# A change to a kernel

A Trainium2 kernel in raw Bass. Each change is traced through the code before it is run; then its result is given, and at the end why.

## The inputs

From the reference program:

~~~python
kernel_name = 'mk_xattn_ffn_d2_seqx_r8_188b6d'
~~~

The reference program's inputs, by name, type and shape:

~~~text
x: float32 [4, 256, 256]
itok_BxS_13_99985: int32 [4, 256]
ctx_2048: float32 [4, 256, 256]
L0_ffn_Wq: float32 [256, 256]
L0_ffn_Wk: float32 [256, 256]
L0_ffn_Wv: float32 [256, 256]
L0_ffn_Wo: float32 [256, 256]
L0_ffn_w_ln1: float32 [256]
L0_ffn_w_ln2: float32 [256]
L0_ffn_Wr: float32 [8, 256]
L0_ffn_Wg: float32 [8, 512, 256]
L0_ffn_Wu: float32 [8, 512, 256]
L0_ffn_Wd: float32 [8, 256, 512]
L1_xattn_w: float32 [256]
L1_xattn_u: float32 [256]
L1_ffn_w1: float32 [1024, 256]
L1_ffn_w2: float32 [256, 1024]
~~~

## The kernel

This version passes the check below. Parts that the changes do not touch are left out, as marked.

~~~python
import concourse.bass as bass
from concourse import mybir
from contextlib import ExitStack
def mixed_block_kernel(nc, x, ids, ctx_t, wqkv_t, wo_t, wr_t, wexp, ln1, ln2, decay, decay_row, bonus, w1_t, w2_t, out):
    F = mybir.dt.float32
    R = mybir.dt.float32r
    BF = mybir.dt.bfloat16
    I32 = mybir.dt.int32
    U32 = mybir.dt.uint32
    ALU = mybir.AluOpType
    ACT = mybir.ActivationFunctionType
    AX = mybir.AxisListType.X
    P = 128
    D = 256
    KC = D // P
    N = x.shape[0]
    NT = N // P
    B = 4
    S = N // B
    TB = S // P
    NE_A = ctx_t.shape[1]
    H = 16
    HD = D // H
    NE = wexp.shape[0]
    INTER = 512
    IC = INTER // P
    WE = wexp.shape[2]
# ... lines 28 to 31 left out
    EPS = 1e-5
# ... lines 33 to 35 left out
    with ctx:
        base = ctx.enter_context(ExitStack())
        def sb(scope, name, shape, dt=F):
            return scope.enter_context(nc.sbuf_tensor(name, shape, dt))
        def sem(name):
            return ctx.enter_context(nc.semaphore(name))
        x_sb = sb(base, "x_sb", [P, NT, D])
        res = sb(base, "res", [P, NT, D])
        ctx_sb = sb(base, "ctx_sb", [P, KC, NE_A * D])
        h_t = sb(base, "h_t", [P, KC, N])
        wqkv = sb(base, "wqkv", [P, KC, 3 * D])
        wo = sb(base, "wo", [P, KC, D])
        wr = sb(base, "wr", [P, KC, NE])
        w1q = sb(base, "w1q", [P, KC, F1], BF)
        w2q = sb(base, "w2q", [P, FC, D], BF)
        ident = sb(base, "ident", [P, P])
# ... lines 52 to 62 left out
        ln2_row = sb(base, "ln2_row", [P, D])
# ... lines 64 to 66 left out
        t_row = sb(base, "t_row", [KC, KC, S])
        w_neg = sb(base, "w_neg", [P, KC])
        e_bias = sb(base, "e_bias", [P, KC])
        ids_sb = sb(base, "ids_sb", [P, NT], I32)
# ... lines 71 to 82 stand in the diff
        gate = sb(base, "gate", [P, 4, NT])
        sel_f = sb(base, "sel_f", [P, 2, NT])
# ... lines 85 to 104 left out
        slot_tok = sb(base, "slot_tok", [P, NSE], I32)
        wabs = sb(base, "wabs", [P, 2])
# ... lines 107 to 112 stand in the diff
        scope_p = ExitStack()
        ring_hi = sb(scope_p, "ring_hi", [P, RING * WE - H // 2 * S])
        q_pack2 = sb(scope_p, "q_pack2", [P, H // 2, S], R)
# ... lines 116 to 129 left out
        a_u = sb(scope_a, "a_u", [P, 2, D])
        a_sig = sb(scope_a, "a_sig", [P, 2, D])
        a_act = sb(scope_a, "a_act", [P, 2, D])
        a_acthi = sb(scope_a, "a_acthi", [P, 2, KC, P], R)
# ... lines 134 to 146 left out
        rden = sb(scope_b, "rden", [P, 2, H])
        if CLEAR > 0:
            clear = sb(scope_b, "clear", [P, CLEAR])
        q_pack0 = sb(scope_b, "q_pack0", [P, H // 2, S], R)
# ... lines 151 to 160 stand in the diff
        ho_t = sb(scope_e, "ho_t", [P, 2, KC, P])
        x2_n = sb(scope_e, "x2_n", [P, 2, D])
        x2_t = sb(scope_e, "x2_t", [P, 2, KC, P])
# ... lines 164 to 199 left out
        bank = [ctx.enter_context(nc.psum_tensor(f"bank{i}", [P, 512], F)) for i in range(8)]
        qk_dram = nc.dram_tensor("qk_dram", (B, 2, 2, P, KC * S), F, kind="Internal").ap()
# ... lines 202 to 210 left out
        consts = sem("consts")
# ... lines 212 to 214 left out
        stats_in = [sem(f"stats_in{i}") for i in range(5)]
        rstd_in = [sem(f"rstd_in{i}") for i in range(5)]
# ... lines 217 to 220 left out
        w_scale_in = sem("w_scale_in")
# ... lines 222 to 228 left out
        a_u_in = sem("a_u_in")
        a_sig_in = sem("a_sig_in")
        a_act_in = sem("a_act_in")
        a_tr2 = sem("a_tr2")
        a_hi2_in = sem("a_hi2_in")
        a_lo2_in = sem("a_lo2_in")
        a_down = sem("a_down")
# ... lines 236 to 240 left out
        b_xn = sem("b_xn")
# ... lines 242 to 245 left out
        b_lo = sem("b_lo")
        parts_out = [sem(f"parts_out{b}") for b in range(B)]
        pack_in = [sem(f"pack_in{b}") for b in range(B)]
        pack_ones = sem("pack_ones")
        b_v = sem("b_v")
        b_vaug = sem("b_vaug")
        s_done = sem("s_done")
        max_done = sem("max_done")
        nm_tr = sem("nm_tr")
        nm_row = sem("nm_row")
# ... lines 256 to 260 left out
        o_copied = sem("o_copied")
        ep_ot = sem("ep_ot")
        ep_h = sem("ep_h")
        ep_ht = sem("ep_ht")
        ep_htc = sem("ep_htc")
        ep_wo = sem("ep_wo")
        ep_xn = sem("ep_xn")
        ep_xt = sem("ep_xt")
        ep_xtc = sem("ep_xtc")
        ep_lg = sem("ep_lg")
        ep_lgc = sem("ep_lgc")
        x12_in = sem("x12_in")
        xn_out = [sem(f"xn_out{i}") for i in range(2)]
# ... lines 274 to 319 left out
        d_out = sem("d_out")
        out_done = [sem(f"out_done{i}") for i in range(2)]
# ... lines 322 to 354 stand in the diff
        KEY_BANK = [4, 5, 7, 3]
        EXP_BANK = [6, 2, 6, 2]
# ... lines 357 to 362 left out
        def _(sp):
            xv = x.rearrange("(i p) d -> p i d", p=P)
            sp.dma_start(x_sb[:, 0:2, :], xv[:, 0:2, :]).then_inc(in_x[0], 16)
            sp.dma_start(ctx_sb[:, :, :], ctx_t.rearrange("(k p) e f -> p k (e f)", p=P)).then_inc(in_ctx, 16)
            sp.dma_start(ids_sb[:, :], ids).then_inc(in_small, 16)
            sp.dma_start(x_sb[:, 2:NT, :], xv[:, 2:NT, :]).then_inc(in_x[1], 16)
            for dst, src in ((ln1_sb, ln1), (ln2_row, ln2.to_broadcast([P, D])), (decay_sb, decay), (w_row, decay_row), (bonus_sb, bonus)):
                sp.dma_start(dst[:, :], src).then_inc(in_small, 16)
# ... lines 371 to 380 left out
            def load_pack(b):
# ... lines 382 to 386 left out
                for qk, pack, order in ((0, q_pack, (0, 1, 0)), (1, k_pack, (0, 0, 1))):
                    for odd in range(2):
                        for c, part in enumerate(order):
                            r0 = 64 * odd + HD * c
                            src = qk_dram[b, qk, part].rearrange("(o d c) (k n) -> o d (c k) n", o=2, d=HD, k=KC)[odd]
                            sp.dma_start(pack[b][r0:r0 + HD, :, :].bitcast(F), src).then_inc(pack_in[b], 16)
            def store_parts(b):
                for qk in range(2):
                    sp.wait_ge(b_lo, 2 * b + qk + 1)
                    sp.dma_start(qk_dram[b, qk].rearrange("l p (k n) -> p l k n", k=KC),
                                 qk_parts[:, qk, :, :, :].bitcast(F)).then_inc(parts_out[b], 16)
            def store_max(b):
                sp.wait_ge(nm_row, b + 1)
                for odd in range(2):
                    r0 = 64 * odd + 3 * HD
                    sp.dma_start(q_pack[b][r0:r0 + 1, :, :].bitcast(F), negmax_t[odd:H:2, :].bitcast(F)).then_inc(nm_in[b], 16)
            def store_x2(i):
                sp.wait_ge(ep_xn, i + 1)
                sp.dma_start(xn_dram[i * P:(i + 1) * P, :], x2_n[:, i % 2, :]).then_inc(xn_out[i % 2], 16)
            store_parts(0)
            load_pack(0)
# ... lines 408 to 416 stand in the diff
            for i in range(TB):
                store_x2(i)
# ... lines 419 to 421 left out
            sp.wait_ge(st_done, 3 * H)
# ... lines 423 to 436 left out
        def _(pool):
            g = nc.gpsimd
            chain = [0]
            def link(ins):
                chain[0] += 1
                ins.then_inc(pool_chain, 1)
                pool.wait_ge(pool_chain, chain[0])
# ... lines 444 to 450 stand in the diff
                            base=0, pattern=[[-1, P]], channel_multiplier=1).then_inc(consts, 1)
            for i in range(2):
                rsqrt(0, i).then_inc(rstd_in[0], 1)
# ... lines 454 to 460 left out
            for i in range(2, NT):
                rsqrt(0, i).then_inc(rstd_in[0], 1)
# ... lines 463 to 482 left out
            pool.sem_inc(consts, 1)
            for b in range(2):
                g.memset(k_pack[b][:, :, :].bitcast(F), 1.0).then_inc(pack_ones, 1)
            pool.wait_ge(in_attn_w, 48)
            pool.wait_ge(in_small, 96)
            for k in range(KC):
                last = g.tensor_scalar(wqkv[:, k, :], wqkv[:, k, :], ln1_sb[:, k:k + 1], 1.0, ALU.mult, ALU.mult)
            last.then_inc(wqkv_scaled, 1)
            for i in range(NT):
# ... lines 492 to 504 stand in the diff
            for i in range(2):
                g.memset(v_aug[:, i, :, :, :], 1.0).then_inc(pack_ones, 1)
# ... lines 507 to 513 left out
            for m in range(NP + HP):
                if m < NP:
                    for n in (2 * m, 2 * m + 1):
                        pool.wait_ge(exp_done, n + 1)
                        diag = E_sb[:, n % E_RING, :]
                        g.affine_select(out=diag[:, 0:P], in_=diag[:, 0:P], compare_op=ALU.is_ge, fill=0.0,
                                        base=0, pattern=[[1, P]], channel_multiplier=-1)
# ... lines 521 to 531 stand in the diff
            for u in range(2):
                pool.wait_ge(xn_out[u], 16 * (NT // 2))
# ... lines 534 to 541 left out
            pool.wait_ge(stats_in[2], NT)
            for i in range(NT):
                g.tensor_tensor(x_sb[:, i, :], x_sb[:, i, :], res[:, i, :], ALU.add).then_inc(x12_in, 1)
# ... lines 545 to 595 left out
        def _(act):
# ... lines 597 to 611 left out
            def a_shares2(i):
                act.wait_ge(a_down, 2 * i + 1)
                if i >= 2:
                    act.wait_ge(a_x, i - 1)
                for e in range(2):
                    last = a.activation(a_y[:, i % 2, e, :], bank[2][:, e * D:(e + 1) * D], ACT.Copy,
                                        scale=emask[:, e, i:i + 1])
                last.then_inc(a_y01, 1)
            def b_turned(i):
                act.wait_ge(b_tr, i + 1)
                a.activation(h_t[:, :, i * P:(i + 1) * P], bank[6][:, 0:D].rearrange("p (k n) -> p k n", k=KC),
                             ACT.Copy).then_inc(b_ht, 1)
            def b_high(m):
                b, qk = m // 2, m % 2
                act.wait_ge(b_qk, m + 1)
                if b >= 1:
                    act.wait_ge(parts_out[b - 1], 32)
                a.activation(qk_parts[:, qk, 0, :, :], bank[7][:, :].rearrange("p (k n) -> p k n", k=KC),
                             ACT.Copy, scale=(HD ** -0.5 if qk == 0 else 1.0)).then_inc(b_hi, 1)
            a_first(0)
# ... lines 632 to 657 stand in the diff
                    act.wait_ge(av_done, H * (b - 1))
# ... lines 659 to 673 stand in the diff
                    for n in (2 * m, 2 * m + 1):
                        act.wait_ge(st_done, n + 1)
                        if n >= E_RING:
                            act.wait_ge(av_done, n - E_RING + 1)
# ... lines 678 to 699 stand in the diff
                act.wait_ge(m_tr, s + 1)
                if s >= 2:
                    act.wait_ge(m_u, s - 1)
                a.activation(xg_hi[:, s % 2, :, :].rearrange("p k n -> p (k n)"), bank[0][:, 0:D],
                             ACT.Copy).then_inc(m_xhi, 1)
            def m_silu(s):
                act.wait_ge(m_g, s + 1)
                a.activation(sil[:, s % 2, :], bank[1 + s % 2][:, :], ACT.Silu).then_inc(m_sil, 1)
            def m_ahigh(s):
                act.wait_ge(m_at, s + 1)
                a.activation(act_hi[:, s % 2, :, :].rearrange("p k n -> p (k n)"), bank[5][:, :],
                             ACT.Copy).then_inc(m_ahi, 1)
# ... lines 712 to 791 left out
        def _(dve):
            v = nc.vector
            chain = [0]
            def link(ins):
                chain[0] += 1
                ins.then_inc(dve_chain, 1)
                dve.wait_ge(dve_chain, chain[0])
# ... lines 799 to 801 left out
            def normalise(dst, kind, i, src, factor=None):
                return v.tensor_scalar(dst, src, mv[:, kind, i, 0:1],
                                       rs[:, kind, i:i + 1] if factor is None else factor,
                                       ALU.subtract, ALU.mult)
# ... lines 806 to 849 left out
            def a_gate(i):
                dve.wait_ge(a_sig_in, i + 1)
                if i >= 2:
                    dve.wait_ge(a_tr2, i - 1)
                v.tensor_tensor(a_act[:, i % 2, :], a_sig[:, i % 2, :], a_u[:, i % 2, :], ALU.mult)\
                    .then_inc(a_act_in, 1)
            def a_low2(i):
                dve.wait_ge(a_hi2_in, i + 1)
                v.tensor_tensor(a_actlo[:, i % 2, :, :].rearrange("p k n -> p (k n)"), bank[5][:, 0:D],
                                a_acthi[:, i % 2, :, :].rearrange("p k n -> p (k n)").bitcast(F), ALU.subtract)\
                    .then_inc(a_lo2_in, 1)
            def a_others(i):
                dve.wait_ge(a_down, 2 * (i + 1))
                dve.wait_ge(a_y01, i + 1)
                for e in range(2):
                    y = a_y[:, i % 2, e, :]
                    last = v.scalar_tensor_tensor(y, bank[3][:, e * D:(e + 1) * D], emask[:, 2 + e, i:i + 1], y,
                                                  ALU.mult, ALU.add)
                last.then_inc(a_y_in, 1)
            def b_stats(i):
                dve.wait_ge(a_x, i + 1)
# ... lines 871 to 880 stand in the diff
                v.scalar_tensor_tensor(qk_parts[:, qk, 1, :, :], bank[7][:, :].rearrange("p (k n) -> p k n", k=KC),
                                       HD ** -0.5 if qk == 0 else 1.0, qk_parts[:, qk, 0, :, :].bitcast(F),
                                       ALU.mult, ALU.subtract).then_inc(b_lo, 1)
            def quantise(step):
                j = step // 3
                raw, dst = ((w1_raw, w1q), (w2_raw, w2q))[j]
                if step % 3 == 0:
                    link(v.tensor_scalar(raw, raw, wscale[:, j:j + 1], MAGIC, ALU.mult, ALU.add))
                elif step % 3 == 1:
                    link(v.tensor_scalar(raw, raw, MAGIC + 1.0, MAGIC - 1.0, ALU.min, ALU.max))
                else:
                    last = v.tensor_scalar(dst[:, :, :].rearrange("p k n -> p (k n)"), raw, MAGIC, None, ALU.subtract)
                    if j == 1:
                        last.then_inc(w_quant, 1)
            def row_max(m):
                b, h = where(m)
# ... lines 897 to 904 stand in the diff
                        out=junk[:, m % 2, t * P:t * P + keys], in0=row_banks(b)[h % 2][:, t * P:t * P + keys],
                        in1=causal[:, 2 * P - keys:2 * P], scale=1.0, scalar=-3e38, op0=ALU.add, op1=ALU.max,
                        accum_out=negmax[:, b % 2, t, h:h + 1])
                last.then_inc(max_done, 1)
            a_low(0)
            a_low(1)
            for i in range(2, 4):
                stats(0, i, x_sb[:, i, :])
# ... lines 913 to 928 stand in the diff
                if i + 1 < NT:
# ... lines 930 to 979 stand in the diff
                piece = slice(e * WE + j * WE // W_PIECES, e * WE + (j + 1) * WE // W_PIECES)
                link(v.tensor_copy(we_hi[:, piece], we_lo[:, piece].bitcast(F)))
                low = v.tensor_tensor(we_lo[:, piece], we_lo[:, piece].bitcast(F), we_hi[:, piece].bitcast(F),
                                      ALU.subtract)
# ... lines 984 to 1004 stand in the diff
            link(last)
# ... lines 1006 to 1009 left out
            v.tensor_tensor(picked[:, 0:NT, :], onehot[:, 0, :, :], onehot[:, 1, :, :], ALU.add).then_inc(picked_in, 1)
# ... lines 1011 to 1162 left out
        def _(pe):
            t_ = nc.tensor
# ... lines 1165 to 1168 left out
            def transpose_d(dst, src, chunks=KC, idt=None):
                for k in range(chunks):
                    last = t_.transpose(dst[:, k * P:(k + 1) * P], src[:, k * P:(k + 1) * P],
                                        ident[:, :] if idt is None else idt)
                return last
# ... lines 1174 to 1193 left out
            def a_middle(i):
                pe.wait_ge(a_act_in, i + 1)
                if i >= 1:
                    pe.wait_ge(a_lo2_in, i)
                transpose_d(bank[5], a_act[:, i % 2, :]).then_inc(a_tr2, 1)
            def a_lower(i, c):
                pe.wait_ge(a_lo2_in, i + 1)
                if i >= 1:
                    pe.wait_ge(a_y01 if c == 0 else a_y_in, i)
                a_product(i, c, a_acthi, a_actlo, bank[2 + c][:, :]).then_inc(a_down, 1)
            def b_turn(i):
                pe.wait_ge(b_xn, i + 1)
                if i >= 1:
                    pe.wait_ge(b_ht, i)
                transpose_d(bank[6], xn_b[:, i % 2, :]).then_inc(b_tr, 1)
            def b_product(n):
                b, qk = n // 2, n % 2
                if n == 0:
                    pe.wait_ge(wqkv_scaled, 1)
                    pe.wait_ge(w_scale_in, 1)
                else:
                    pe.wait_ge(b_lo, n)
                pe.wait_ge(b_ht, TB * (b + 1))
                for m in range(KC):
                    for k in range(KC):
                        last = t_.matmul(bank[7][:, m * S:(m + 1) * S],
# ... lines 1220 to 1274 stand in the diff
                pe.wait_ge(max_done, H * (b + 1))
                for t in range(TB):
                    last = t_.transpose(row_banks(b)[0][0:H, t * P:(t + 1) * P], negmax[:, b % 2, t, :], ident[:, :])
                last.then_inc(nm_tr, 1)
            def heads_of(r):
                b, j = r // HP, r % HP
                return b, j, [slice(64 * odd, 64 * odd + 3 * HD) for odd in range(2)]
            def score_row_pair(r):
# ... lines 1283 to 1294 stand in the diff
                            last.then_inc(s_done, 1)
            def score_col_pair(r):
# ... lines 1297 to 1308 left out
            def weighted_values(g):
                b = 4 * g // H
# ... lines 1311 to 1319 stand in the diff
                        r = slice(32 * (n % 4), 32 * (n % 4) + 32)
                        E = E_sb[:, n % E_RING, :]
                        if half == 0:
                            t_.matmul(dst[r, 0:S], v_aug[:, b % 2, 0, h, :], E[:, 0:S], start=True, stop=False)
# ... lines 1324 to 1390 stand in the diff
            for i in range(NT):
                reps = NT - i
                last = t_.matmul(bank[1][:, (i + 1) * NE:(NT + 1) * NE].rearrange("p (i e) -> p i e", i=reps),
# ... lines 1394 to 1462 left out
            def c_keys(i):
                b, tt = i // TB, i % TB
                dst = keys_of(b)
# ... lines 1466 to 1472 left out
            def c_result(i):
# ... lines 1474 to 1480 left out
                for j, (st, now) in enumerate(((q_st, e_now), (p_st, e_v))):
                    for k in range(KC):
                        dst = bank[i % 2][:, (1 - j) * D + k * P:(1 - j) * D + (k + 1) * P]
# ... lines 1484 to 1537 left out
def kernel(**inputs):
# ... lines 1539 to 1543 left out
    P, D = 128, 256
    x = arr("x")
    wg, wu, wd = arr("L0_ffn_Wg"), arr("L0_ffn_Wu"), arr("L0_ffn_Wd")
    NE, INTER = wg.shape[0], wg.shape[1]
# ... lines 1548 to 1550 left out
    heads, hd = 16, 16
    chunk, part = np.divmod(np.arange(D), P)
    odd_dim, jj = np.divmod(part, heads // 4)
    odd, dim = np.divmod(odd_dim, hd)
# ... lines 1555 to 1583 left out
~~~

## The check

Each version is built for the chip and then run in the instruction-level simulator with its race detector on. The run must end, and the outputs must be finite and agree with the reference within bounds. A version can fail by a data race, a semaphore race, a deadlock, NaN or inf, wrong values, a read of memory that it has not written, or a refusal by the build. The simulator fills memory that was never written with NaN and refuses most reads of bytes that still belong to an earlier tile.

## Change 1, to the kernel above

~~~diff
--- before.py
+++ after.py
@@ -71,12 +71,12 @@
         ids_f = sb(base, "ids_f", [P, NT])
         ge = sb(base, "ge", [P, 3, NT])
         emask = sb(base, "emask", [P, NE_A, NT])
-        neghalf = sb(base, "neghalf", [P, 1])
+        neghalf = sb(base, "neghalf", [P, 2])
         stat6 = sb(base, "stat6", [P, 2, 6])
         mv = sb(base, "mv", [P, 5, NT, 2])
         rs = sb(base, "rs", [P, 5, NT])
         rs_tmp = sb(base, "rs_tmp", [P, 5, NT, 3])
-        rs_qkv = sb(base, "rs_qkv", [P, NT])
+        rs_b = sb(base, "rs_b", [P, NT, 2])
         logit = sb(base, "logit", [P, NT, NE])
         top8 = sb(base, "top8", [P, NT, 8])
         top8i = sb(base, "top8i", [P, NT, 8], U32)
@@ -107,6 +107,10 @@
         wmean = sb(base, "wmean", [P, 2])
         wscale = sb(base, "wscale", [P, 2])
         YB = 4
+        scope_q = ExitStack()
+        qk_parts = sb(scope_q, "qk_parts", [P, 2, 2, KC, S], R)
+        xn_b = sb(scope_q, "xn_b", [P, 2, D])
+        scope_q.close()
         yc = sb(base, "yc", [P, YB, 2, D])
         hc = sb(base, "hc", [P, 2, D])
         RING = 3
@@ -151,10 +155,6 @@
         k_pack0 = sb(scope_b, "k_pack0", [P, H // 2, S], R)
         q_pack = (q_pack0, q_pack2, q_pack1, q_pack0)
         k_pack = (k_pack0, k_pack2, k_pack1, k_pack0)
-        scope_q = ExitStack()
-        qk_parts = sb(scope_q, "qk_parts", [P, 2, 2, KC, S], R)
-        xn_b = sb(scope_q, "xn_b", [P, 2, D])
-        scope_q.close()
         scope_e = ExitStack()
         o_t = sb(scope_e, "o_t", [P, H // 4, S])
         h_tok = sb(scope_e, "h_tok", [P, 2, D])
@@ -322,33 +322,22 @@
         block = ctx.enter_context(nc.Block())
         NP = B * H // 2
         HP = H // 2
-        ROWS = [[8, 9], [10], [11, 12], [13], [14, 15], [16], [17, 18], [19], [20, 21], [22], [23], [],
-                [24, 25], [26], [27, 28], [29], [30, 31]] + [[]] * (NP + HP - 17)
-        NM_AT = {5: 1, 11: 2, 17: 3}
-        FIRST_HEADS = [0] * NT + [3, 6, 9, 12, H]
+        LEAD = 12
+        NM_AT = {HP - LEAD % HP + (b - 2) * HP: b for b in range(1, B)}
+        P_AT = {1: 6, 3: 7}
+        QUANT_AT = 2
         W_PIECES = 4
-        V_AT = 1
-        QUANT_AT = 3
         SPLIT_AT = [2 * HP, 3 * HP]
-        EP_OT = [1, 2]
-        EP_HT = [2, 3]
-        EP_WO = [3, 4]
-        EP_RMS = [4, 5]
-        EP_XT = [5, 6]
-        EP_LG = [6, 7]
-        def ep_banks(i):
-            return (bank[2], bank[3]) if i == NT - 1 else (bank[0], bank[1])
-        def x2_bank(i):
-            return ep_banks(i)[i % 2]
+        EP_OT, EP_HT, EP_WO, EP_RMS, EP_XT, EP_LG = 1, 2, 3, 4, 5, 6
+        V_AT = 4
+        EP_X, EP_Y, EP_Z = 0, 1, 7
         def row_banks(b):
             return bank[0:2] if b == 0 else bank[2:4]
-        def first_heads(i):
-            return range(FIRST_HEADS[i], FIRST_HEADS[i + 1])
         def where(n):
             return n // H, n % H
-        def ep_tiles(m, at):
+        def ep_batch(m, at):
             b, hp = m // HP, m % HP
-            return [(b - 1) * TB + t for t in range(TB) if b >= 1 and hp == at[t]]
+            return b - 1 if b >= 1 and hp == at else None
         def quad_at(m):
             g = m // 2 - 1
             return g if m % 2 == 0 and 0 <= g < NP // 2 else None
@@ -408,9 +397,9 @@
             store_parts(1)
             load_pack(1)
             store_parts(2)
-            store_parts(3)
             store_max(0)
             load_pack(2)
+            store_parts(3)
             store_max(1)
             load_pack(3)
             store_max(2)
@@ -444,7 +433,7 @@
             def rsqrt(kind, i):
                 pool.wait_ge(stats_in[kind], i + 1)
                 link(g.tensor_scalar(rs_tmp[:, kind, i, 0:1], mv[:, kind, i, 1:2], EPS, 1.0, ALU.add, ALU.mult))
-                return g.tensor_tensor(rs[:, kind, i:i + 1], rs_tmp[:, kind, i, 0:1], neghalf[:, :], ALU.pow)
+                return g.tensor_tensor(rs[:, kind, i:i + 1], rs_tmp[:, kind, i, 0:1], neghalf[:, 0:1], ALU.pow)
             link(g.memset(neghalf[:, :], -0.5))
             link(g.memset(ident[:, :], 0.0))
             g.affine_select(out=ident[:, :], in_=ident[:, :], compare_op=ALU.not_equal, fill=1.0,
@@ -492,13 +481,10 @@
                 pool.wait_ge(a_y_in, i + 1)
                 link(g.tensor_tensor(x_sb[:, i, :], x_sb[:, i, :], a_y[:, i % 2, 0, :], ALU.add))
                 g.tensor_tensor(x_sb[:, i, :], x_sb[:, i, :], a_y[:, i % 2, 1, :], ALU.add).then_inc(a_x, 1)
-                link(rsqrt(1, i))
-                link(g.tensor_tensor(rs_tmp[:, 1, i, 1:2], rs[:, 1, i:i + 1], rs[:, 1, i:i + 1], ALU.mult))
-                link(g.tensor_tensor(rs_tmp[:, 1, i, 1:2], rs_tmp[:, 1, i, 1:2], mv[:, 1, i, 1:2], ALU.mult))
-                link(g.tensor_scalar(rs_tmp[:, 1, i, 1:2], rs_tmp[:, 1, i, 1:2], EPS, 1.0, ALU.add, ALU.mult))
-                link(g.tensor_tensor(rs_tmp[:, 1, i, 2:3], rs_tmp[:, 1, i, 1:2], neghalf[:, :], ALU.pow))
-                g.tensor_tensor(rs_qkv[:, i:i + 1], rs[:, 1, i:i + 1], rs_tmp[:, 1, i, 2:3], ALU.mult)\
-                    .then_inc(rstd_in[1], 1)
+                pool.wait_ge(stats_in[1], i + 1)
+                g.tensor_scalar(rs_tmp[:, 1, i, 0:1], mv[:, 1, i, 1:2], EPS, 1.0, ALU.add, ALU.mult)
+                link(g.tensor_scalar(rs_tmp[:, 1, i, 1:2], mv[:, 1, i, 1:2], 1.0 + EPS, EPS * EPS, ALU.mult, ALU.add))
+                g.tensor_tensor(rs_b[:, i, :], rs_tmp[:, 1, i, 0:2], neghalf[:, :], ALU.pow).then_inc(rstd_in[1], 1)
             pool.wait_ge(a_down, 2 * NT)
             pool.wait_ge(stats_in[1], NT)
             g.memset(k_pack[2][:, :, :].bitcast(F), 1.0).then_inc(pack_ones, 1)
@@ -521,11 +507,12 @@
                         g.affine_select(out=diag[:, 2 * P:3 * P], in_=diag[:, 2 * P:3 * P], compare_op=ALU.is_ge,
                                         fill=0.0, base=0, pattern=[[1, P]], channel_multiplier=-1)\
                             .then_inc(mask_done, 1)
-                for i in ep_tiles(m, EP_WO):
-                    pool.wait_ge(stats_in[2], i + 1)
-                    link(g.tensor_scalar(rs_tmp[:, 2, i, 1:2], rs_tmp[:, 2, i, 1:2], EPS, 1.0, ALU.add, ALU.mult))
-                    g.tensor_tensor(rs[:, 2, i:i + 1], rs_tmp[:, 2, i, 1:2], neghalf[:, :], ALU.pow)\
-                        .then_inc(rstd_in[2], 1)
+                bt = ep_batch(m, EP_WO)
+                if bt is not None:
+                    tiles = slice(bt * TB, (bt + 1) * TB)
+                    pool.wait_ge(stats_in[2], TB * (bt + 1))
+                    link(g.tensor_scalar(rs_tmp[:, 2, tiles, 1], rs_tmp[:, 2, tiles, 1], EPS, 1.0, ALU.add, ALU.mult))
+                    g.tensor_tensor(rs[:, 2, tiles], rs_tmp[:, 2, tiles, 1], neghalf[:, :], ALU.pow).then_inc(rstd_in[2], 1)
             pool.wait_ge(st_done, B * H)
             split_expert(RING - 1)
             pool.wait_ge(route_tok, 1)
@@ -632,26 +619,27 @@
             a_first(1)
             act.wait_ge(emask_in, 1)
             a_share(0)
-            for i in range(NT + 4):
-                if i < NT:
-                    act.wait_ge(a_u_in, i + 1)
-                    a.activation(a_sig[:, i % 2, :], a_u[:, i % 2, :], ACT.Silu).then_inc(a_sig_in, 1)
+            for i in range(NT):
+                act.wait_ge(a_u_in, i + 1)
+                a.activation(a_sig[:, i % 2, :], a_u[:, i % 2, :], ACT.Silu).then_inc(a_sig_in, 1)
                 if i >= 4:
                     b_high(i - 4)
-                if i < NT:
-                    act.wait_ge(a_tr2, i + 1)
-                    if i >= 2:
-                        act.wait_ge(a_down, 2 * (i - 1))
-                    a.activation(a_acthi[:, i % 2, :, :].rearrange("p k n -> p (k n)"), bank[5][:, 0:D],
-                                 ACT.Copy).then_inc(a_hi2_in, 1)
+                act.wait_ge(a_tr2, i + 1)
+                if i >= 2:
+                    act.wait_ge(a_down, 2 * (i - 1))
+                a.activation(a_acthi[:, i % 2, :, :].rearrange("p k n -> p (k n)"), bank[5][:, 0:D],
+                             ACT.Copy).then_inc(a_hi2_in, 1)
                 if i + 1 < NT:
                     a_share(i + 1)
                 if i + 2 < NT:
                     a_first(i + 2)
-                if i < NT:
-                    a_shares2(i)
-                if 2 <= i < NT + 2:
+                a_shares2(i)
+                if i >= 2:
                     b_turned(i - 2)
+            b_high(4)
+            b_turned(6)
+            b_high(5)
+            b_turned(7)
             def v_copy(b):
                 act.wait_ge(b_v, b + 1)
                 if b >= 2:
@@ -659,15 +647,13 @@
                 if b < 2:
                     act.wait_ge(pack_ones, 5)
                 a.activation(v_aug[:, b % 2, :, :, 0:HD],
-                             bank[1][:, :].rearrange("p (t h d) -> p t h d", t=TB, h=H), ACT.Copy).then_inc(b_vaug, 1)
+                             bank[EP_X][:, :].rearrange("p (t h d) -> p t h d", t=TB, h=H), ACT.Copy).then_inc(b_vaug, 1)
             def nm_copy(b):
                 act.wait_ge(nm_tr, b + 1)
                 if b >= 1:
                     act.wait_ge(nm_in[b - 1], 32)
                 a.activation(negmax_t[:, :], row_banks(b)[0][0:H, 0:S], ACT.Copy, scale=-1.0).then_inc(nm_row, 1)
-            v_copy(0)
             nm_copy(0)
-            act.wait_ge(parts_out[B - 1], 32)
             for m in range(NP + HP):
                 b, hp = m // HP, m % HP
                 if m < NP:
@@ -678,22 +664,28 @@
                         a.activation(E_sb[:, n % E_RING, :], bank[4 + n % 2][:, 0:3 * P], ACT.Exp).then_inc(exp_done, 1)
                 if m in NM_AT:
                     nm_copy(NM_AT[m])
+                if m in P_AT:
+                    b_high(P_AT[m])
+                bt = ep_batch(m, EP_HT)
+                if bt is not None:
+                    act.wait_ge(ep_ht, bt + 1)
+                    a.activation(ho_t[:, :, :, :].rearrange("p t k n -> p (t k n)"), bank[EP_Z][:, :], ACT.Copy)\
+                        .then_inc(ep_htc, 1)
+                bt = ep_batch(m, EP_XT)
+                if bt is not None:
+                    act.wait_ge(ep_xt, bt + 1)
+                    a.activation(x2_t[:, :, :, :].rearrange("p t k n -> p (t k n)"), bank[EP_Y][:, :], ACT.Copy)\
+                        .then_inc(ep_xtc, 1)
+                if m == 0:
+                    v_copy(0)
+                if hp == V_AT and b + 1 < B:
+                    v_copy(b + 1)
                 gidx = quad_at(m)
                 if gidx is not None:
                     act.wait_ge(av_done, 4 * (gidx + 1))
                     if gidx >= 4:
-                        act.wait_ge(ep_ot, TB * (gidx // 4))
-                    a.activation(o_t[:, gidx % 4, :], bank[6 + gidx % 2][:, 0:S], ACT.Copy).then_inc(o_copied, 1)
-                if hp == V_AT and b + 1 < B:
-                    v_copy(b + 1)
-                for i in ep_tiles(m, EP_HT):
-                    act.wait_ge(ep_ht, i + 1)
-                    a.activation(ho_t[:, i % TB, :, :], ep_banks(i)[1][:, 0:D].rearrange("p (k n) -> p k n", k=KC),
-                                 ACT.Copy).then_inc(ep_htc, 1)
-                for i in ep_tiles(m, EP_XT):
-                    act.wait_ge(ep_xt, i + 1)
-                    a.activation(x2_t[:, i % TB, :, :], x2_bank(i)[:, 0:D].rearrange("p (k n) -> p k n", k=KC),
-                                 ACT.Copy).then_inc(ep_xtc, 1)
+                        act.wait_ge(ep_ot, gidx // 4)
+                    a.activation(o_t[:, gidx % 4, :], bank[6][:, 0:S], ACT.Copy).then_inc(o_copied, 1)
             act.wait_ge(gate_d, 1)
             a.activation(gate[:, 1, :], gate[:, 0, :], ACT.Exp).then_inc(gate_e, 1)
             def m_xhigh(s):
@@ -871,10 +863,10 @@
                 stats(1, i, x_sb[:, i, :])
             def b_norm(i):
                 dve.wait_ge(rstd_in[1], i + 1)
-                normalise(res[:, i, :], 1, i, x_sb[:, i, :])
+                normalise(res[:, i, :], 1, i, x_sb[:, i, :], rs_b[:, i, 0:1])
                 if i >= 2:
                     dve.wait_ge(b_tr, i - 1)
-                normalise(xn_b[:, i % 2, :], 1, i, x_sb[:, i, :], rs_qkv[:, i:i + 1]).then_inc(b_xn, 1)
+                normalise(xn_b[:, i % 2, :], 1, i, x_sb[:, i, :], rs_b[:, i, 1:2]).then_inc(b_xn, 1)
             def b_low(m):
                 qk = m % 2
                 dve.wait_ge(b_hi, m + 1)
@@ -897,8 +889,6 @@
                 dve.wait_ge(s_done, m + 1)
                 if h == 0 and b >= 2:
                     dve.wait_ge(nm_tr, b - 1)
-                if h == 0 and b >= 1:
-                    dve.wait_ge(nm_row, b)
                 for t in range(TB):
                     keys = (t + 1) * P
                     last = v.tensor_tensor_reduce(
@@ -913,16 +903,14 @@
             a_select(0)
             for i in range(4, NT):
                 stats(0, i, x_sb[:, i, :])
-            for i in range(NT + 4):
-                if i < NT:
-                    a_gate(i)
+            for i in range(NT):
+                a_gate(i)
                 if i + 2 < NT:
                     a_norm(i + 2)
-                if 1 <= i <= NT:
+                if i >= 1:
                     a_others(i - 1)
-                if i < NT:
-                    a_low2(i)
-                if 2 <= i < NT + 2:
+                a_low2(i)
+                if i >= 2:
                     b_norm(i - 2)
                 if i >= 4:
                     b_low(i - 4)
@@ -930,50 +918,79 @@
                     a_select(i + 1)
                 if i + 2 < NT:
                     a_low(i + 2)
-                if 1 <= i <= NT:
+                if i >= 1:
                     b_stats(i - 1)
-                if i == NT:
-                    dve.wait_ge(consts, 2)
-                for m in first_heads(i):
-                    row_max(m)
                 if i == 1:
                     dve.wait_ge(in_ffn_w, 32)
                     v.tensor_reduce(wabs[:, 0:1], w1_raw, AX, ALU.add, apply_absolute_value=True)
                     v.tensor_reduce(wabs[:, 1:2], w2_raw, AX, ALU.add, apply_absolute_value=True).then_inc(w_abs_in, 1)
-                if 0 <= i - QUANT_AT < 6:
-                    quantise(i - QUANT_AT)
                 if i == 2:
                     dve.wait_ge(w_tot, 1)
                     link(v.tensor_scalar(wmean[:, :], bank[7][:, 0:2], 1.0 / (F1 * D), EPS, ALU.mult, ALU.max))
                     v.reciprocal(wscale[:, :], wmean[:, :]).then_inc(w_scale_in, 1)
-            def ep_norm(i):
-                t = i % TB
-                dve.wait_ge(ep_ot, i + 1)
-                o = ep_banks(i)[0][:, :].rearrange("p (h c) -> p h c", h=H)
-                link(v.reciprocal(rden[:, t, :], o[:, :, HD]))
-                if i >= 2:
-                    dve.wait_ge(ep_ht, i - 1)
-                v.tensor_tensor(h_tok[:, t, :].rearrange("p (h d) -> p h d", h=H), o[:, :, 0:HD],
-                                rden[:, t, :].unsqueeze(2).to_broadcast([P, H, HD]), ALU.mult).then_inc(ep_h, 1)
-            def ep_add(i):
-                dve.wait_ge(ep_wo, i + 1)
-                link(v.tensor_tensor(res[:, i, :], ep_banks(i)[1][:, D:2 * D], res[:, i, :], ALU.add))
-                link(v.bn_stats(stat6[:, i % 2, :], res[:, i, :]))
-                link(v.bn_aggr(mv[:, 2, i, :], stat6[:, i % 2, :]))
-                v.scalar_tensor_tensor(rs_tmp[:, 2, i, 1:2], mv[:, 2, i, 0:1], mv[:, 2, i, 0:1], mv[:, 2, i, 1:2],
-                                       ALU.mult, ALU.add).then_inc(stats_in[2], 1)
-            def ep_rms(i):
-                dve.wait_ge(rstd_in[2], i + 1)
-                if i >= 2:
-                    dve.wait_ge(ep_xt, i - 1)
-                    dve.wait_ge(xn_out[i % 2], 16 * (i // 2))
-                v.scalar_tensor_tensor(x2_n[:, i % 2, :], res[:, i, :], rs[:, 2, i:i + 1], ln2_row[:, :],
-                                       ALU.mult, ALU.mult).then_inc(ep_xn, 1)
-            def ep_top(i):
-                dve.wait_ge(ep_lg, i + 1)
-                link(v.tensor_copy(logit[:, i, :], x2_bank(i)[:, D:D + NE]))
-                link(v.max(top8[:, i, :], logit[:, i, :]))
-                v.max_index(top8i[:, i, :], top8[:, i, :], logit[:, i, :]).then_inc(ep_lgc, 1)
+                if 0 <= i - QUANT_AT < 3:
+                    if i == QUANT_AT:
+                        dve.wait_ge(w_scale_in, 1)
+                    for step in range(2 * (i - QUANT_AT), 2 * (i - QUANT_AT) + 2):
+                        quantise(step)
+            def row_pair(r):
+                for n in (2 * r, 2 * r + 1):
+                    row_max(n)
+            a_others(7)
+            dve.wait_ge(consts, 2)
+            row_pair(0)
+            b_low(4)
+            b_norm(6)
+            b_stats(7)
+            row_pair(1)
+            row_pair(2)
+            b_low(5)
+            row_pair(3)
+            b_norm(7)
+            for r in range(4, LEAD):
+                row_pair(r)
+            def ep_norm(bt):
+                dve.wait_ge(ep_ot, bt + 1)
+                for t, src in enumerate((bank[EP_X], bank[EP_Y])):
+                    o = src[:, :].rearrange("p (h c) -> p h c", h=H)
+                    last = v.reciprocal(rden[:, t, :], o[:, :, HD])
+                link(last)
+                for t, src in enumerate((bank[EP_X], bank[EP_Y])):
+                    o = src[:, :].rearrange("p (h c) -> p h c", h=H)
+                    v.tensor_tensor(h_tok[:, t, :].rearrange("p (h d) -> p h d", h=H), o[:, :, 0:HD],
+                                    rden[:, t, :].unsqueeze(2).to_broadcast([P, H, HD]), ALU.mult).then_inc(ep_h, 1)
+            def ep_add(bt):
+                dve.wait_ge(ep_wo, bt + 1)
+                tiles = range(bt * TB, (bt + 1) * TB)
+                both = res[:, bt * TB:(bt + 1) * TB, :].rearrange("p t d -> p (t d)")
+                link(v.tensor_tensor(both, bank[EP_X][:, :], both, ALU.add))
+                for i in tiles:
+                    last = v.bn_stats(stat6[:, i % 2, :], res[:, i, :])
+                link(last)
+                for i in tiles:
+                    last = v.bn_aggr(mv[:, 2, i, :], stat6[:, i % 2, :])
+                link(last)
+                for i in tiles:
+                    v.scalar_tensor_tensor(rs_tmp[:, 2, i, 1:2], mv[:, 2, i, 0:1], mv[:, 2, i, 0:1], mv[:, 2, i, 1:2],
+                                           ALU.mult, ALU.add).then_inc(stats_in[2], 1)
+            def ep_rms(bt):
+                dve.wait_ge(rstd_in[2], bt + 1)
+                for i in range(bt * TB, (bt + 1) * TB):
+                    if bt >= 1:
+                        dve.wait_ge(xn_out[i % 2], 16 * bt)
+                    v.scalar_tensor_tensor(x2_n[:, i % 2, :], res[:, i, :], rs[:, 2, i:i + 1], ln2_row[:, :],
+                                           ALU.mult, ALU.mult).then_inc(ep_xn, 1)
+            def ep_top(bt):
+                dve.wait_ge(ep_lg, bt + 1)
+                tiles = range(bt * TB, (bt + 1) * TB)
+                link(v.tensor_copy(logit[:, bt * TB:(bt + 1) * TB, :].rearrange("p t e -> p (t e)"),
+                                   bank[EP_Z][:, 0:TB * NE]))
+                for i in tiles:
+                    last = v.max(top8[:, i, :], logit[:, i, :])
+                link(last)
+                for i in tiles:
+                    last = v.max_index(top8i[:, i, :], top8[:, i, :], logit[:, i, :])
+                last.then_inc(ep_lgc, 1)
             def split_piece(e, j):
                 if j == 0:
                     dve.wait_ge(in_expert[e], 16)
@@ -984,21 +1001,18 @@
                 if j == W_PIECES - 1:
                     low.then_inc(split_done, 1)
             for m in range(NP + HP):
-                for r in ROWS[m]:
-                    for n in (2 * r, 2 * r + 1):
-                        row_max(n)
-                for i in ep_tiles(m, EP_OT):
-                    ep_norm(i)
-                for i in ep_tiles(m, EP_WO):
-                    ep_add(i)
-                for i in ep_tiles(m, EP_RMS):
-                    ep_rms(i)
-                for i in ep_tiles(m, EP_LG):
-                    ep_top(i)
+                for at, piece in ((EP_OT, ep_norm), (EP_WO, ep_add), (EP_RMS, ep_rms), (EP_LG, ep_top)):
+                    bt = ep_batch(m, at)
+                    if bt is not None:
+                        piece(bt)
+                if m in P_AT:
+                    b_low(P_AT[m])
+                if m + LEAD < NP:
+                    row_pair(m + LEAD)
                 for e, at in enumerate(SPLIT_AT):
                     if 0 <= m - at < W_PIECES:
                         split_piece(e, m - at)
-            dve.wait_ge(ep_lgc, NT)
+            dve.wait_ge(ep_lgc, B)
             v.tensor_tensor(gate[:, 0, :], top8[:, :, 1], top8[:, :, 0], ALU.subtract).then_inc(gate_d, 1)
             for c in range(2):
                 last = v.tensor_copy(sel_f[:, c, :], top8i[:, :, c])
@@ -1220,55 +1234,33 @@
                                          wqkv[:, k, qk * D + m * P:qk * D + (m + 1) * P],
                                          h_t[:, k, b * S:(b + 1) * S], start=(k == 0), stop=(k == KC - 1))
                 last.then_inc(b_qk, 1)
-            def score_rows(m):
-                b, h = where(m)
-                if h == 0:
-                    pe.wait_ge(pack_in[b], 192)
-                if m >= 2:
-                    pe.wait_ge(max_done, m - 1)
-                r = slice(64 * (h % 2), 64 * (h % 2) + 3 * HD)
-                q, k = q_pack[b], k_pack[b]
-                dst = row_banks(b)[h % 2]
-                for t in range(TB):
-                    last = t_.matmul(dst[:, t * P:t * P + (t + 1) * P], q[r, h // 2, t * P:(t + 1) * P],
-                                     k[r, h // 2, 0:(t + 1) * P], start=True, stop=True)
-                last.then_inc(s_done, 1)
             a_first(0)
             a_first(1)
             for c in range(2):
                 a_upper(0, c)
-            for i in range(NT + 4):
+            for i in range(NT):
                 if i + 1 < NT:
                     a_upper(i + 1, 0)
-                if i < NT:
-                    a_middle(i)
+                a_middle(i)
                 if i + 1 < NT:
                     a_upper(i + 1, 1)
-                if i < NT:
-                    a_lower(i, 0)
+                a_lower(i, 0)
                 if i + 2 < NT:
                     a_first(i + 2)
-                if 2 <= i < NT + 2:
+                if i >= 2:
                     b_turn(i - 2)
-                if i < NT:
-                    a_lower(i, 1)
+                a_lower(i, 1)
                 if i == 2:
                     pe.wait_ge(w_abs_in, 1)
                     pe.wait_ge(consts, 2)
                     t_.matmul(bank[7][:, 0:2], ones_f[:, :], wabs[:, :], start=True, stop=True).then_inc(w_tot, 1)
-                heads = first_heads(i)
-                if i == NT - 1:
-                    pe.wait_ge(a_u_in, NT)
-                for m in heads[:2]:
-                    score_rows(m)
-                if 3 <= i < NT + 3:
+                if i >= 3:
                     b_product(i - 3)
-                for m in heads[2:]:
-                    score_rows(m)
+            pe.wait_ge(a_u_in, NT)
             def v_proj(b):
                 for t in range(TB):
                     for k in range(KC):
-                        last = t_.matmul(bank[1][:, t * D:(t + 1) * D], h_t[:, k, b * S + t * P:b * S + (t + 1) * P],
+                        last = t_.matmul(bank[EP_X][:, t * D:(t + 1) * D], h_t[:, k, b * S + t * P:b * S + (t + 1) * P],
                                          wqkv[:, k, 2 * D:3 * D], start=(k == 0), stop=(k == KC - 1))
                 last.then_inc(b_v, 1)
             def max_rows(b):
@@ -1283,12 +1275,14 @@
                 b, j, parts = heads_of(r)
                 if j == 0:
                     pe.wait_ge(pack_in[b], 192)
-                    pe.wait_ge(nm_row, b)
-                pe.wait_ge(max_done, 2 * r)
+                    if b >= 2:
+                        pe.wait_ge(nm_row, b)
+                if r >= 1:
+                    pe.wait_ge(max_done, 2 * r)
                 q, k = q_pack[b], k_pack[b]
                 for t in range(TB):
                     for odd in range(2):
-                        last = t_.matmul(bank[2 + odd][:, t * P:t * P + (t + 1) * P],
+                        last = t_.matmul(row_banks(b)[odd][:, t * P:t * P + (t + 1) * P],
                                          q[parts[odd], j, t * P:(t + 1) * P], k[parts[odd], j, 0:(t + 1) * P],
                                          start=True, stop=True)
                         if t == TB - 1:
@@ -1311,9 +1305,9 @@
                 pe.wait_ge(mask_done, 4 * g + 4)
                 if g % 4 == 0:
                     pe.wait_ge(b_vaug, b + 1)
-                if g >= 2:
-                    pe.wait_ge(o_copied, g - 1)
-                dst = bank[6 + g % 2]
+                if g >= 1:
+                    pe.wait_ge(o_copied, g)
+                dst = bank[6]
                 for half in range(TB):
                     for n in range(4 * g, 4 * g + 4):
                         h = n % H
@@ -1324,67 +1318,81 @@
                         else:
                             t_.matmul(dst[r, P:S], v_aug[:, b % 2, 1, h, :], E[:, S:S + P], start=False, stop=True)\
                                 .then_inc(av_done, 1)
-            pe.wait_ge(b_lo, 2 * B)
-            pe.wait_ge(max_done, H)
-            v_proj(0)
+            def ep_turn_o(bt):
+                pe.wait_ge(o_copied, 4 * (bt + 1))
+                pe.wait_ge(b_vaug, min(bt + 2, B))
+                if bt >= 1:
+                    pe.wait_ge(ep_xtc, bt)
+                for t in range(TB):
+                    for gr in range(H // 4):
+                        last = t_.transpose(bank[(EP_X, EP_Y)[t]][:, gr * P:(gr + 1) * P], o_t[:, gr, t * P:(t + 1) * P],
+                                            ident[:, :])
+                last.then_inc(ep_ot, 1)
+            def ep_turn_h(bt):
+                pe.wait_ge(ep_h, TB * (bt + 1))
+                if bt >= 1:
+                    pe.wait_ge(ep_lgc, bt)
+                for t in range(TB):
+                    last = transpose_d(bank[EP_Z][:, t * D:(t + 1) * D], h_tok[:, t, :])
+                last.then_inc(ep_ht, 1)
+            def ep_out(bt):
+                pe.wait_ge(ep_htc, bt + 1)
+                for t in range(TB):
+                    for k in range(KC):
+                        last = t_.matmul(bank[EP_X][:, t * D:(t + 1) * D], ho_t[:, t, k, :], wo[:, k, :],
+                                         start=(k == 0), stop=(k == KC - 1))
+                last.then_inc(ep_wo, 1)
+            def ep_turn_x(bt):
+                pe.wait_ge(ep_xn, TB * (bt + 1))
+                for t in range(TB):
+                    last = transpose_d(bank[EP_Y][:, t * D:(t + 1) * D], x2_n[:, t, :])
+                last.then_inc(ep_xt, 1)
+            def ep_logits(bt):
+                pe.wait_ge(ep_xtc, bt + 1)
+                for t in range(TB):
+                    for k in range(KC):
+                        last = t_.matmul(bank[EP_Z][:, t * NE:(t + 1) * NE], x2_t[:, t, k, :], wr[:, k, :],
+                                         start=(k == 0), stop=(k == KC - 1))
+                last.then_inc(ep_lg, 1)
+            score_row_pair(0)
+            score_row_pair(1)
+            b_product(5)
+            score_row_pair(2)
+            b_turn(6)
+            score_row_pair(3)
+            score_row_pair(4)
+            b_turn(7)
+            for r in range(5, HP):
+                score_row_pair(r)
             max_rows(0)
-            pe.wait_ge(b_vaug, 1)
+            for r in range(HP, LEAD):
+                score_row_pair(r)
             for m in range(NP + HP):
                 b, hp = m // HP, m % HP
                 if m < NP:
                     score_col_pair(m)
                 if m in NM_AT:
                     max_rows(NM_AT[m])
-                for r in ROWS[m][:1]:
-                    score_row_pair(r)
+                if m in P_AT:
+                    b_product(P_AT[m])
+                for at, piece in ((EP_OT, ep_turn_o), (EP_HT, ep_turn_h), (EP_WO, ep_out), (EP_XT, ep_turn_x),
+                                  (EP_LG, ep_logits)):
+                    bt = ep_batch(m, at)
+                    if bt is not None:
+                        piece(bt)
+                if m == 0:
+                    pe.wait_ge(nm_row, 1)
+                    v_proj(0)
                 if hp == V_AT and b + 1 < B:
                     pe.wait_ge(b_vaug, b + 1)
-                    if b >= 2:
-                        pe.wait_ge(ep_lgc, TB * (b - 1))
+                    if b >= 1:
+                        pe.wait_ge(stats_in[2], TB * b)
                     v_proj(b + 1)
-                for i in ep_tiles(m, EP_OT):
-                    t = i % TB
-                    pe.wait_ge(o_copied, 4 * b)
-                    if 1 <= i < NT - 1:
-                        pe.wait_ge(ep_h, i)
-                    if 2 <= i < NT - 1:
-                        pe.wait_ge(ep_lgc, i if t == 0 else i - 1)
-                    for gr in range(H // 4):
-                        last = t_.transpose(ep_banks(i)[0][:, gr * P:(gr + 1) * P], o_t[:, gr, t * P:(t + 1) * P],
-                                            ident[:, :])
-                    last.then_inc(ep_ot, 1)
-                for i in ep_tiles(m, EP_WO):
-                    t = i % TB
-                    pe.wait_ge(ep_htc, i + 1)
-                    for k in range(KC):
-                        last = t_.matmul(ep_banks(i)[1][:, D:2 * D], ho_t[:, t, k, :], wo[:, k, :],
-                                         start=(k == 0), stop=(k == KC - 1))
-                    last.then_inc(ep_wo, 1)
-                for i in ep_tiles(m, EP_HT):
-                    t = i % TB
-                    pe.wait_ge(ep_h, i + 1)
-                    if 1 <= i < NT - 1:
-                        pe.wait_ge(stats_in[2], i)
-                    pe.wait_ge(b_vaug, min(b + 2, B))
-                    transpose_d(ep_banks(i)[1], h_tok[:, t, :]).then_inc(ep_ht, 1)
-                for i in ep_tiles(m, EP_LG):
-                    t = i % TB
-                    pe.wait_ge(ep_xtc, i + 1)
-                    for k in range(KC):
-                        last = t_.matmul(x2_bank(i)[:, D:D + NE], x2_t[:, t, k, :], wr[:, k, :],
-                                         start=(k == 0), stop=(k == KC - 1))
-                    last.then_inc(ep_lg, 1)
-                for i in ep_tiles(m, EP_XT):
-                    t = i % TB
-                    pe.wait_ge(ep_xn, i + 1)
-                    pe.wait_ge(ep_h, b * TB)
-                    pe.wait_ge(stats_in[2], i + 1)
-                    transpose_d(x2_bank(i), x2_n[:, i % 2, :]).then_inc(ep_xt, 1)
+                if m + LEAD < NP:
+                    score_row_pair(m + LEAD)
                 gidx = quad_at(m)
                 if gidx is not None:
                     weighted_values(gidx)
-                for r in ROWS[m][1:]:
-                    score_row_pair(r)
             pe.wait_ge(picked_in, 1)
             flat = picked[:, :, :].rearrange("p i e -> p (i e)")
             t_.matmul(bank[1][:, 0:(NT + 1) * NE], earlier[:, :], flat, start=True, stop=False)
~~~

### Trace

1. Hunks in order.
- neghalf widens to [P,2]; rs_qkv [P,NT] becomes rs_b [P,NT,2].
- qk_parts and xn_b move to just before yc and hc, and their scope closes there.
- Schedule constants: ROWS and FIRST_HEADS go; LEAD, a computed NM_AT, P_AT, EP_* scalars and EP_X/Y/Z (banks 0, 1, 7) arrive.
- SP: store_parts(3) moves after load_pack(2).
- Pool: rsqrt reads neghalf[:, 0:1]; kind-1 chain shortened; kind-2 batched by two tiles.
- ACT: loop cut to NT, b_high(4), b_high(5), b_turned(6), b_turned(7) trail; b_high(6), b_high(7) enter the main loop; v_copy reads bank 0; o_t is copied from bank 6 only.
- DVE: factor operands, nm_row wait dropped, loops reordered, quantise packed two steps per trip, ep_* batched.
- PE: score_rows removed, row pairs go through row_banks, ep_* batched, main loop rebuilt.

2. Space and alias. qk_parts is 2*2*2*256*4 = 8192 bytes per partition, xn_b 2048. yc is 4*2*256*4 = 8192, hc 2048. The freed range is covered exactly, and o_t no longer overlays qk_parts, which now lives into the main loop. yc and hc are used in left-out lines.

3. Kind-1 arithmetic. Column 0 is v+EPS, column 1 is v(1+EPS)+EPS². The old product was (v+e)^-½ * (v/(v+e)+e)^-½, which equals (v(1+e)+e²)^-½. Values agree. The pow takes [P,2] against neghalf [P,2]: equal shapes. The first tensor_scalar is not linked, only the second. Does the pow read column 0 too early? Each Q7 core serves its own 16 partitions for every instruction and takes up an instruction after its share of the previous one, as the Trainium skill's GPSIMD Engine Reference puts it; the wait on the later one also stands between. No cross-partition read occurs. Closed.

4. First loop, PE against ACT and DVE. At i=4 b_product(1) waits b_lo 1, given by DVE b_low(0) at i=4 after ACT b_high(0). At i=7 b_product(4) waits b_lo 4 (DVE b_low(3), i=7) and b_ht 6 (ACT b_turned(5), i=7, fed by b_turn(5) issued earlier in the same PE trip). It progresses.

5. Interlude. PE: pairs 0, 1, b_product(5), pair 2, b_turn(6), pairs 3, 4, b_turn(7), pairs 5..7, max_rows(0), pairs 8..11. DVE: a_others(7), pair 0, b_low(4), b_norm(6), b_stats(7), pairs 1, 2, b_low(5), pair 3, b_norm(7), pairs 4..11. ACT: b_high(4), b_turned(6), b_high(5), b_turned(7), nm_copy(0). b_product(5) needs b_lo 5: DVE b_low(4) after pair 0. Present. b_turned(6) needs b_turn(6), which needs pair 2's `max_done` 4 from DVE pair 1. Present. b_low(5) needs b_high(5) after b_turned(6): supplied. b_turn(7) needs b_norm(7) after DVE pair 3; PE pair 4 needs max_done 8 and is ahead. No cycle here.

6. Banks. Pair 0 writes banks 0 and 1 after `pe.wait_ge(a_u_in, NT)`. Pair 8 writes banks 2 and 3 after max_rows(0) waited max_done 16, which DVE reaches only after a_others(7), itself waiting a_y01 8; so the ACT and DVE readers of banks 2 and 3 have finished. v_proj(0) writes bank 0 at m=0 after nm_row 1, so nm_copy(0)'s read is over.

7. SP. store_parts(2) needs b_lo 6 from the interlude, then store_max(0) needs nm_row 1, from nm_copy(0) before ACT's loop. store_parts(3) needs b_lo 7 and 8, from P_AT trips m=1 and m=3; load_pack(2)'s wait lines are left out. At m=1 b_product(6) waits b_lo 6 and b_ht 8, both available; ACT b_high(6) waits parts_out[2] 32, already queued on SP. At m=3 b_product(7) waits b_lo 7, from DVE m=1. Good.

8. NM_AT needs real numbers. `{HP - LEAD % HP + (b - 2) * HP: b for b in range(1, B)}` with HP = 8, LEAD = 12, 12 % 8 = 4.
- b=1: 8 - 4 - 8 = -4.
- b=2: 8 - 4 + 0 = 4.
- b=3: 8 - 4 + 8 = 12.
The dict is {-4: 1, 4: 2, 12: 3}. The loop `for m in range(NP + HP)` starts at 0, so key -4 is never met: max_rows(1) and nm_copy(1) are never issued. The old table was {5: 1, 11: 2, 17: 3}.

9. Does the early key for b=2 block? At m=4 PE does score_col_pair(4), then max_rows(2), whose line is `pe.wait_ge(max_done, H * (b + 1))`, that is 48. Row pairs issued by PE so far: 0..11 before the loop, then m+LEAD for m=0..3, namely 12..15. That is 16 pairs, 32 heads. Each row_max ends in one `last.then_inc(max_done, 1)`, so max_done can reach 32. Pair 16 is issued at m=4 only after max_rows(2), in the same in-order stream, by `if m + LEAD < NP: score_row_pair(m + LEAD)`.

10. Could DVE raise max_done otherwise? row_max(32) waits `s_done, m + 1` = 33, which comes only from PE pair 16. Nothing else in the printed lines increments max_done. So PE holds at 32 against 48, DVE holds at s_done 33, and ACT's nm_copy(2) holds at nm_tr 3 with only one posted. A closed cycle, on every schedule.

11. A second form: even past that wait, score_row_pair(16) has b=2 and j=0, with `pe.wait_ge(nm_row, b)` = 2, while only nm_copy(0) has run. Also SP store_max(1) waits nm_row 2, and would then store batch 2's maxima.

12. Anything before m=4? The first weighted_values(0) at m=2 writes bank 6 after b_turned(7) has finished, since ACT issues that before the exps whose mask_done it awaits. At m=0 the v_copy waits pack_ones 5. ep_batch first returns at m=9, beyond the stop. Trips m=0..3 show no unordered access in printed lines.

13. Quantise: i = 2, 3, 4 gives steps 0..5, with w_scale_in waited at i=2 just after the reciprocal. Complete.

14. Weighing: the schedule before m=4 traces clean; at m=4 PE waits for a count of 48 when at most 32 can be posted, independent of timing. Later points are not reached. The forecast is a hang.

Verdict before the run: it deadlocks (chance of passing: 2 in 100).

### Result

The version deadlocked.

~~~text
DeadlockException: Deadlock detected!
simulate(): machine quiescent with 37 timeline(s) still parked — deadlock:
  core 0 I-1089: parked on SemWait { wait: SyncWait { sync_type: semaphore, id: 167, ant_name: Some("nm_tr"), wait_mode: sem_ge_imm, wait_value: Some(3), wait_reg: None }, receive_overhead_ns: 4 }
  core 0 I-130: parked on SemWait { wait: SyncWait { sync_type: semaphore, id: 168, ant_name: Some("nm_row"), wait_mode: sem_ge_imm, wait_value: Some(2), wait_reg: None }, receive_overhead_ns: 0 }
  core 0 I-2163: parked on SemWait { wait: SyncWait { sync_type: semaphore, id: 165, ant_name: Some("s_done"), wait_mode: sem_ge_imm, wait_value: Some(33), wait_reg: None }, receive_overhead_ns: 11 }
  core 0 I-3496: parked on SemWait { wait: SyncWait { sync_type: semaphore, id: 166, ant_name: Some("max_done"), wait_mode: sem_ge_imm, wait_value: Some(48), wait_reg: None }, receive_overhead_ns: 29 }
  core 0 I-434: parked on SemWait { wait: SyncWait { sync_type: semaphore, id: 174, ant_name: Some("exp_done"), wait_mode: sem_ge_imm, wait_value: Some(11), wait_reg: None }, receive_overhead_ns: 35 }
[cut]
~~~

## Trying a fix

Steps 8 to 10 found it: `max_done` 48 is PE's `max_rows(2)`, `s_done` 33 DVE's pair 16, `nm_tr` 3 ACT's `nm_copy(2)`. `NM_AT` must map trip (b+1)*HP-LEAD to b, giving 4, 12, 20; `(b - 2)` is one batch early. Message cut.

~~~diff
--- before.py
+++ after.py
@@ -324,5 +324,5 @@
         HP = H // 2
         LEAD = 12
-        NM_AT = {HP - LEAD % HP + (b - 2) * HP: b for b in range(1, B)}
+        NM_AT = {HP - LEAD % HP + (b - 1) * HP: b for b in range(1, B)}
         P_AT = {1: 6, 3: 7}
         QUANT_AT = 2
~~~

The table becomes {4: 1, 12: 2, 20: 3}. Before those trips PE has issued 16, 24 and 32 pairs, so the counts 32, 48 and 64 can be met, and `nm_row` 2 precedes pair 16. Score columns of batch 1 start at trip 8, after its maxima. Trips past 4 now run for the first time: the batched epilogue and left-out waits of `load_pack` could hide a second fault, though the printed bank handovers hold. Chance of passing: 87 in 100.

The patched version passed the check.

The run confirms that the repaired keys let every wait be met, so the patch cures the fault and gives up nothing of the change; the patched version was not run on a chip. One word goes too far: `NM_AT` "must" hold 20. Keys 4 and 12 are forced, but `if m + LEAD < NP` issues no row pair at trip 20, so a slightly later key for batch 3 would not close this cycle.

## Why change 1 failed

A wait on PE's in-order queue must not count work that only later entries of that queue release. The rule comes from the code; DVE's wait for `s_done` 33 follows from it. Before the change, the hand-written `ROWS` kept it: pairs 8 to 15 stood in trips 0 to 4, ahead of the old key 5. A chip would hang too, which no run shows.

The trace in hindsight. Steps 8 to 10 decided it, and the runs bear them out.

One false step. Step 11 says SP "would then store batch 2's maxima". Even past PE's wait, `max_rows(2)` would be only the second to post `nm_tr`, while `nm_copy(2)` needs a third, so `nm_row` stays at 1 and nothing is stored.

Steps 2, 7 and 12 rested partly on left-out lines: the users of `yc` and `hc`, the waits in `load_pack`, and the body of `score_col_pair`. The first run says nothing of trips after m = 4; the patched version went through them and passed.

To carry over. Where a schedule constant is replaced by a formula, evaluate every key against the loop's range, then compare the count waited at each key with what the entries already issued on the same in-order queue can release.
